# A change to a kernel

A Trainium2 kernel in raw Bass. Each change is traced through the code before it is run; then its result is given, and at the end why.

## The inputs

From the reference program:

~~~python
kernel_name = 'mk_decoder_postln_d1_seqx_r2_cdb7c6'
~~~

The reference program's inputs, by name, type and shape:

~~~text
x: float32 [4, 1024, 512]
ctx_1024: float32 [4, 1024, 512]
L0_attn_wq: float32 [512, 512]
L0_attn_bq: float32 [512]
L0_attn_wk: float32 [512, 512]
L0_attn_bk: float32 [512]
L0_attn_wv: float32 [512, 512]
L0_attn_bv: float32 [512]
L0_attn_wo: float32 [512, 512]
L0_attn_bo: float32 [512]
L0_attn_pw1: float32 [3, 256, 512]
L0_attn_pb1: float32 [3, 256]
L0_attn_pw2: float32 [3, 16, 256]
L0_attn_pb2: float32 [3, 16]
L0_attn_sw1: float32 [256, 512]
L0_attn_sb1: float32 [256]
L0_attn_sw2: float32 [3, 256]
L0_attn_sb2: float32 [3]
L0_xattn_W_Q: float32 [16, 512, 32]
L0_xattn_W_K: float32 [16, 512, 32]
L0_xattn_W_V: float32 [16, 512, 32]
L0_xattn_g_w: float32 [512, 512]
L0_xattn_g_b: float32 [512]
L0_xattn_out_w: float32 [512, 512]
L0_xattn_out_b: float32 [512]
L0_ffn_clip_x: float32 [1]
L0_ffn_clip_down: float32 [1]
L0_ffn_w_gate: float32 [1408, 512]
L0_ffn_w_up: float32 [1408, 512]
L0_ffn_w_down: float32 [512, 1408]
~~~

## The kernel

This version passes the check below. Parts that the changes do not touch are left out, as marked.

~~~python
from contextlib import ExitStack
import numpy as np
import concourse.bass as bass
from concourse import mybir
F32 = mybir.dt.float32
F16 = mybir.dt.float16
BF16 = mybir.dt.bfloat16
ALU = mybir.AluOpType
ACT = mybir.ActivationFunctionType
AXX = mybir.AxisListType.X
P = 128
B, L, D, H, HD = 4, 1024, 512, 16, 32
NT = L // P
I = 1408
# ... lines 15 to 17 left out
US = 1.0 / (XS * WS)
# ... lines 19 to 39 left out
        self.at, self.before, self.now, self.turn = {}, {}, [None] * n, {}
# ... lines 41 to 67 left out
class Phase:
# ... lines 69 to 75 left out
    def sb(self, n, shape, dt):
        return self.ctx.enter_context(self.nc.sbuf_tensor(f"{self.name}_{n}", shape, dt))
    def banks(self, n, k, dt=F32):
        return [self.ctx.enter_context(
            self.nc.psum_tensor(f"{self.name}_{n}{i}", [P, 512 if dt == F32 else 1024], dt)) for i in range(k)]
# ... lines 81 to 98 left out
    def put(self, engine, item, length, end=None, ok=None, begin=None, tail=0.17):
# ... lines 100 to 104 left out
        item, length, end, _, begin, tail = piece
# ... lines 106 to 157 left out
def attention_plan():
    flow = Flow()
    flow.alone = ("splitx", "nwlo")
    put, after = flow.put, flow.after
# ... lines 162 to 165 left out
    V, S, M, Q, W, R = [], [], [], [], [], []
# ... lines 167 to 181 left out
    def pe_item(stream, place, item, length, end, ok=None, begin=None, tail=0.25):
# ... lines 183 to 247 left out
    def maxima(u, j, qt, hf, place):
# ... lines 249 to 255 left out
        def end():
            done.add(("nm2", u))
            bank = ("maxend", u)
            def made():
                done.add(bank)
                put("ACT", bank, 0.75, lambda: (give_bank(bank), after(1.3, lambda: done.add(("neg", u)))),
                    lambda: not u or has(("neg", u - 1)))
            V.insert(0, (u, (bank, 0.1, made, lambda: bank_ok("maxend"), lambda: take_bank(bank), 0.25)))
# ... lines 264 to 393 left out
    def bias():
# ... lines 395 to 433 left out
    bias()
# ... lines 435 to 446 left out
    for b in range(B):
        u = 4 * b
        for qb, p0, k0 in ((1, 4.1, 0), (0, 4.5, 4)):
# ... lines 450 to 492 left out
def attention_phase(nc, A, x1d, share, keep, vr, cth, x1_out):
    ph = Phase(nc, "a")
    sb = ph.sb
    order, yields, num, adder, slots = attention_plan()
    bk, ob, pf, stage, on, xt, ctx = (slots[n] for n in ("bk", "ob", "pf", "stage", "on", "xt", "ctx"))
    eps = sb("eps", [P, 1], F32)
# ... lines 499 to 532 left out
    st, ag = sb("st", [P, 4, 6], F32), sb("ag", [P, 4, 2], F32)
    sd, rs, mr = sb("sd", [P, 4], F32), sb("rs", [P, 4], F32), sb("mr", [P, 4], F32)
# ... lines 535 to 540 left out
    bank, obank = ph.banks("mx", 7), ph.banks("o", 1)
# ... lines 542 to 556 left out
    w_hi, x_hi, qk_act, oc_act, p_exp, neg_act, o_hi, pol_act, sd_act, nw_hi = ph.sems(
        "w_hi x_hi qk_act oc_act p_exp neg_act o_hi pol_act sd_act nw_hi")
    w_lo, nw_lo, xm_dve, max_dve, nm2_dve, qk_lo, sum_dve, ri_dve, rr_dve, rt_dve, o_dve, wo_dve, bn_dve, ag_dve, rs_dve = ph.sems(
        "w_lo nw_lo xm_dve max_dve nm2_dve qk_lo sum_dve ri_dve rr_dve rt_dve o_dve wo_dve bn_dve ag_dve rs_dve")
# ... lines 561 to 569 left out
    def bank_of(key):
        return bank[bk.at[key]]
# ... lines 572 to 673 left out
    def scalar(act):
        w = Passed(act)
        for it in order["ACT"]:
# ... lines 677 to 749 left out
            elif kind == "qk":
# ... lines 751 to 753 left out
                if n == "q":
                    scale, bias = qsc[:, b, g:g + 1], qbi[:, b, g:g + 1]
                    w.wait_ge(pol_dve, 24 if b == 0 else 48)
                else:
                    scale, bias = US, bqk[:, 4 + g:5 + g]
# ... lines 759 to 763 left out
                act.activation(parts[n][0][:, cs], pb[:, :], ACT.Identity, bias=bias, scale=scale)
                act.activation(pb[:, :], pb[:, :], ACT.Identity, bias=bias, scale=scale).then_inc(qk_act, 1)
# ... lines 766 to 810 left out
            elif kind == "wonorm":
                w.wait_ge(eps_pool, 1)
                for k in range(4):
                    w.wait_ge(ag_dve, num[("wo", *key, k)])
                act.activation(sd[:, :], ag[:, :, 1], ACT.Sqrt, bias=eps[:, 0:1]).then_inc(sd_act, 1)
            elif kind == "woout":
# ... lines 817 to 819 left out
                act.activation(y[:, :], y[:, :], ACT.Identity, bias=mr[:, k:k + 1], scale=rs[:, k:k + 1]).then_inc(tn_act, 1)
    def vector(dve):
        w = Passed(dve)
        for it in order["DVE"]:
# ... lines 824 to 1014 left out
            elif kind == "wo":
# ... lines 1016 to 1022 left out
                if ahead:
                    w.wait_ge(sd_act, num[("wonorm", *ahead)])
                    w.wait_ge(rs_dve, 2 * num[("wonorm", *ahead)])
                w.wait_ge(wo_dve, num[it])
                dve.bn_stats(st[:, k, :], y[:, :]).then_inc(bn_dve, 1)
                w.wait_ge(bn_dve, num[it])
                dve.bn_aggr(ag[:, k, :], st[:, k, :]).then_inc(ag_dve, 1)
            elif kind == "wonorm":
                n, ahead = num[it], half_ahead(*key)
                w.wait_ge(sd_act, n)
                if ahead:
                    w.wait_ge(tn_act, num[("woout", *ahead, 3)])
                dve.reciprocal(rs[:, :], sd[:, :]).then_inc(rs_dve, 1)
                w.wait_ge(rs_dve, 2 * n - 1)
                dve.scalar_tensor_tensor(mr[:, :], ag[:, :, 0], -1.0, rs[:, :], ALU.mult, ALU.mult).then_inc(rs_dve, 1)
    def gpsimd(pool):
        w = Passed(pool)
        pool.memset(eps[:, :], EPS).then_inc(eps_pool, 1)
# ... lines 1041 to 1233 left out
def retention_plan():
    flow = Flow()
    flow.rank = RANK
    put, after = flow.put, flow.after
    pj = Slots(6)
# ... lines 1239 to 1256 left out
    def pe_item(stream, place, item, length, end, ok=None, begin=None, tail=0.25):
# ... lines 1258 to 1355 left out
    def scores(n, place):
# ... lines 1357 to 1368 left out
        def var():
            put("ACT", ("sd", *u), 1.6, lambda: put("DVE", ("ri", *u), 0.12, lambda: put("ACT", ("rx", *u), 0.53, lambda: put(
# ... lines 1371 to 1385 left out
    def out_tile(b, hf, k, places):
# ... lines 1387 to 1392 left out
        def out():
            give(("out", *key))
            done.add(("out", *key))
            k0, end = normed_with(b, hf, k)
            if k + 1 == end:
                put("ACT", ("norm", b, hf, k0), 0.6 if (b, hf) == HALVES[-1] else 2.8,
                    lambda: put("DVE", ("norm", b, hf, k0), 0.3, lambda: scale(k0, end)))
        def scale(k0, end):
            for i in range(k0, end):
# ... lines 1402 to 1405 left out
        def stored(i):
            done.add(("st", b, hf, i))
        loads.append((places[0] - 0.4, lambda: put("SP", ("y", *key), 0.5, lambda: after(3.5, landed), lambda: (b, hf) == (0, 0) or has(
            ("am", *HALVES[HALVES.index((b, hf)) - 1], k), ("st", *HALVES[HALVES.index((b, hf)) - 1], k)))))
# ... lines 1410 to 1493 left out
def retention_phase(nc, A, x1d, x2d, amax, share, keep, V, cth, x1_out, x1_end, xlast, xlast_out, wsc, wq):
    ph = Phase(nc, "r")
    sb = ph.sb
    order, num, pj, fstage, fint = retention_plan()
    eps = sb("eps", [P, 1], F32)
# ... lines 1499 to 1515 left out
    S = sb("S", [P, NT, 4, HD], F32)
# ... lines 1517 to 1527 left out
    st, ag = sb("st", [P, 4, 6], F32), sb("ag", [P, 4, 2], F32)
    sd, rs, mr = (sb(n, [P, 4], F32) for n in ("sd", "rs", "mr"))
# ... lines 1530 to 1532 left out
    bank, ret = ph.banks("pj", 6), ph.banks("rt", 2)
# ... lines 1534 to 1542 left out
    c_hi, v_act, kt_hi, x_hi, q_hi, g_act, sq_act, var_act, rx_act, z_hi, sd_act = ph.sems(
        "c_hi v_act kt_hi x_hi q_hi g_act sq_act var_act rx_act z_hi sd_act")
    c_lo, k_dve, kt_lo, s_dve, x_lo, shf_dve, q_dve, q_lo, a_dve, sqt_dve, var_dve, ri_dve, rt_dve, z_dve = ph.sems(
        "c_lo k_dve kt_lo s_dve x_lo shf_dve q_dve q_lo a_dve sqt_dve var_dve ri_dve rt_dve z_dve")
    o_dve, bn_dve, ag_dve, rs_dve, tn_act, am_dve = ph.sems("o_dve bn_dve ag_dve rs_dve tn_act am_dve")
# ... lines 1548 to 1646 left out
    def scalar(act):
        w = Passed(act)
        for it in order["ACT"]:
# ... lines 1650 to 1652 left out
            elif kind == "xnorm":
                w.wait_ge(init_pool, 1)
                w.wait_ge(xag_dve, 4)
                act.activation(xsd[:, :], xag[:, :, 1], ACT.Sqrt, bias=eps[:, 0:1]).then_inc(xsd_act, 1)
            elif kind == "xn":
                k = key[0]
                w.wait_ge(xrs_dve, 2)
                act.activation(xlast[k][:, :], xlast[k][:, :], ACT.Identity, bias=xmr[:, k:k + 1], scale=xrs[:, k:k + 1]
# ... lines 1661 to 1670 left out
            elif kind == "V":
# ... lines 1672 to 1674 left out
                act.activation(V[:, t, :], bank[pj.at[it]][:, :], ACT.Copy, scale=US).then_inc(v_act, 1)
            elif kind == "kt":
# ... lines 1677 to 1679 left out
                act.activation(kTh[:, :, t * P:(t + 1) * P], bank[pj.at[it]][:, :].rearrange("p (g s) -> p g s", g=4),
                               ACT.Copy).then_inc(kt_hi, 1)
            elif kind == "xT":
# ... lines 1683 to 1686 left out
                act.activation(xTh[:, :, k * P:(k + 1) * P], bank[pj.at[it]][:, :].rearrange("p (g s) -> p g s", g=4),
# ... lines 1688 to 1693 left out
            elif kind == "G":
# ... lines 1695 to 1699 left out
                act.activation(gate[n % 2][:, :], bank[pj.at[it]][:, :], ACT.Silu, bias=gb[:, g:g + 1], scale=US
# ... lines 1701 to 1706 left out
            elif kind == "sd":
# ... lines 1708 to 1711 left out
                act.activation(rv[:, 0, :], vs[:, :], ACT.Sqrt, bias=eps[:, 0:1], scale=1.0 / HD).then_inc(var_act, 1)
# ... lines 1713 to 1723 left out
            elif kind == "fround":
# ... lines 1725 to 1728 left out
                act.activation(fst[i][:, 0:wide], fst[i][:, 0:wide], ACT.Identity, bias=magic[:, 0:1], scale=fwr[:, scale_cols(key)]
                               ).then_inc(fround_act, 1)
            elif kind == "fint":
# ... lines 1732 to 1735 left out
                act.activation(fin[:, 0:wide], fst[fstage.at[key]][:, 0:wide], ACT.Copy, bias=-MAGIC).then_inc(fint_act, 1)
            elif kind == "fcopy":
                wide = P * ffn_blocks(key)
                w.wait_ge(fturn_mm, num[("fturn", *key)])
                act.activation(fst[fstage.at[key]][:, :].bitcast(BF16)[:, 0:wide],
                               bank[pj.at[("fturn", *key)]][:, :].bitcast(BF16)[:, 0:wide], ACT.Copy).then_inc(fcopy_act, 1)
            elif kind == "norm":
                b, hf, k0 = key
                end = normed_with(b, hf, k0)[1]
                w.wait_ge(init_pool, 1)
                w.wait_ge(ag_dve, num[("out", b, hf, end - 1)])
                act.activation(sd[:, k0:end], ag[:, k0:end, 1], ACT.Sqrt, bias=eps[:, 0:1]).then_inc(sd_act, 1)
            elif kind == "tn":
                b, hf, k = key
                w.wait_ge(rs_dve, 2 * num[("norm", b, hf, normed_with(b, hf, k)[0])])
                act.activation(yt[k][:, :], yt[k][:, :], ACT.Identity, bias=mr[:, k:k + 1], scale=rs[:, k:k + 1]
                               ).then_inc(tn_act, 1)
    def vector(dve):
        w = Passed(dve)
        for it in order["DVE"]:
            kind, key, n = it[0], it[1:], num[it]
            if kind == "xstats":
# ... lines 1758 to 1760 left out
                dve.bn_aggr(xag[:, k, :], xst[:, k, :]).then_inc(xag_dve, 1)
# ... lines 1762 to 1771 left out
            elif kind == "K":
                b, t = key
                pb = bank[pj.at[it]]
                pp = pb[:, :].rearrange("p (h i two) -> p h i two", two=2, i=16)
                mp = m2[:, :].rearrange("p (h i two) -> p h i two", two=2, i=16)
# ... lines 1777 to 1787 left out
            elif kind == "kt":
# ... lines 1789 to 1791 left out
                dve.tensor_tensor(kTl[:, :, ks], bank[pj.at[it]][:, :].rearrange("p (g s) -> p g s", g=4), kTh[:, :, ks],
                                  ALU.subtract).then_inc(kt_lo, 1)
            elif kind == "S":
# ... lines 1795 to 1797 left out
                new, kv = S[:, slot(b, t + 1), :, :], bank[pj.at[it]][:, 0:P].rearrange("p (g d) -> p g d", g=4)
# ... lines 1799 to 1807 left out
            elif kind == "xT":
# ... lines 1809 to 1811 left out
                dve.scalar_tensor_tensor(xTl[:, :, ks], bank[pj.at[it]][:, :].rearrange("p (g s) -> p g s", g=4), XS,
                                         xTh[:, :, ks], ALU.mult, ALU.subtract).then_inc(x_lo, 1)
            elif kind == "Q":
                b, hf, g = key
                pb = bank[pj.at[it]]
# ... lines 1817 to 1830 left out
            elif kind == "AD":
# ... lines 1832 to 1837 left out
                dve.tensor_tensor(AD[i % 2][j][:, :].rearrange("p (c n) -> p c n", c=4),
                                  bank[pj.at[it]][:, :].rearrange("p (c n) -> p c n", c=4),
# ... lines 1840 to 1864 left out
            elif kind == "out":
# ... lines 1866 to 1869 left out
                dve.scalar_tensor_tensor(y[:, :], bank[pj.at[it]][:, :], US, y[:, :], ALU.mult, ALU.add).then_inc(o_dve, 1)
                w.wait_ge(o_dve, n)
                dve.bn_stats(st[:, k, :], y[:, :]).then_inc(bn_dve, 1)
                w.wait_ge(bn_dve, n)
                dve.bn_aggr(ag[:, k, :], st[:, k, :]).then_inc(ag_dve, 1)
# ... lines 1875 to 1891 left out
            elif kind == "norm":
                b, hf, k0 = key
                end = normed_with(b, hf, k0)[1]
                w.wait_ge(sd_act, n)
                if b or hf:
                    w.wait_ge(tn_act, num[("tn", *half_before(b, hf), 3)])
                dve.reciprocal(rs[:, k0:end], sd[:, k0:end]).then_inc(rs_dve, 1)
                w.wait_ge(rs_dve, 2 * n - 1)
                dve.scalar_tensor_tensor(mr[:, k0:end], ag[:, k0:end, 0], -1.0, rs[:, k0:end], ALU.mult, ALU.mult
# ... lines 1901 to 1907 left out
    def gpsimd(pool):
        w = Passed(pool)
        pool.memset(eps[:, :], EPS).then_inc(init_pool, 1)
# ... lines 1911 to 1956 left out
    def tensor(pe):
# ... lines 1958 to 1964 left out
        for it in order["PE"]:
# ... lines 1966 to 1971 left out
            pb = bank[pj.at[work]] if work in pj.at else None
# ... lines 1973 to 2014 left out
            elif name == "A":
# ... lines 2016 to 2021 left out
                for cc in range(4):
                    ks, cs = slice((4 * hf + cc) * P, (4 * hf + cc + 1) * P), slice(cc * P, (cc + 1) * P)
                    for s, (u, v) in enumerate(((kTh, qh), (kTh, ql), (kTl, qh))):
                        for j in range(4):
                            js = slice(32 * j, 32 * j + 32)
                            m = pe.matmul(bank[pj.at[("AD", b, hf, g, j)]][:, cs], u[js, g, ks], v[i % 2][js, cs],
# ... lines 2028 to 2075 left out
def normed_rows(n, k):
    return (k, k + 1) if n == NB - 1 else (0, 4)
def ffn_plan():
    flow = Flow()
    flow.rank, flow.alone = FRANK, ("cast.d",)
    put, after = flow.put, flow.after
    pj, tr, xq, i8 = Slots(6), Slots(2), Slots(4), Slots(3)
# ... lines 2083 to 2089 left out
    def pe_item(stream, place, item, length, end, ok=None, begin=None, tail=0.25):
        stream.append((place, (item, length, end, ok, begin, tail)))
    def turned(src, place, ready):
# ... lines 2093 to 2097 left out
        def copied():
            tr.give(src)
            done.add(("copy", src))
        N.append((place - 0.12, lambda: integers(src, 512, ready, lambda: done.add(("whole", src)))))
        pe_item(T, place, ("turn", src), 0.24, made, lambda: room(tr) and has(("whole", src)), lambda: tr.take(src))
# ... lines 2103 to 2114 left out
    def row(m, k):
        ok = (lambda: m < 2 or has(("round", ("x", m - 2, k)))) if m < NB + 2 else (
            lambda: has(("upmm", NB - 1, IT - 1) if m < NB + 4 else ("st", m - NB - 4, k)))
# ... lines 2118 to 2148 left out
        for lo, end in ffn_pieces():
# ... lines 2150 to 2156 left out
    def down(n, k):
# ... lines 2158 to 2167 left out
        def stats():
            done.add(("stats", *key))
            k0, end = normed_rows(n, k)
            if has(*(("stats", n, i) for i in range(k0, end))):
                put("ACT", ("norm", n, k0), 0.3, lambda: put("DVE", ("norm", n, k0), 0.3, lambda: normed(k0, end),
                                                             lambda: n < 2 or has(("tn", n - 2, 3))))
        def normed(k0, end):
            done.add(("norm", n))
            for i in range(k0, end):
# ... lines 2177 to 2180 left out
        def stored(i):
            done.add(("st", n, i))
# ... lines 2183 to 2193 left out
        lo, end = ffn_pieces()[p]
# ... lines 2195 to 2210 left out
        put("DVE", (*key, 0), 0.6 if k else 0.15, T_first)
    def sdr():
        def made():
            done.add("sdrmm")
            put("DVE", ("sdr", 1), 0.6, out, lambda: has(("gatemm", 0, 0)))
        def out():
            pj.give(("sdr",))
            put("DVE", ("sdr", 2), 0.4, lambda: done.add("sdr"), lambda: has(("top", 1)))
        put("POOL", ("sdr", 0), 1.7, lambda: done.add("diag"))
        put("POOL", ("gsc",), 0.4, lambda: done.add("gsc"), lambda: has(("top", 0)))
        pe_item(T, -1.5, ("sdr",), 2.0, made, lambda: room(pj) and has("diag"), lambda: pj.take(("sdr",)))
    for i in range(3):
        done.add(("rfree", i))
        done.add(("sgfree", 0, i))
    flow.order["SP"] += [("gu", it) for it in range(IT)]
    flow.free["SP"] = 5.0
    for k in range(4):
        done.add(("rows", 0, k))
    for it in range(IT):
        after(3.0 + 1.3 * it, lambda it=it: done.add(("gu", it)))
    for c in range(4):
        loads.append((0.3 + 0.1 * c, lambda c=c: put("SP", ("d", c), 0.5, lambda: after(4.0, lambda: done.add(("d", c))))))
    put("ACT", ("init",), 1.4, lambda: None)
    top(0)
    sdr()
    for blk in range(NB):
        for k in range(4):
            turned(("x", blk, k), -0.99 + 0.001 * k if blk == 0 else blk - 0.6 + 0.08 * k,
                   lambda blk=blk, k=k: has(("rows", blk, k), ("top", 0)))
        if blk:
            loads.append((blk - 0.95 if blk > 1 else -0.5, lambda blk=blk: [row(blk, k) for k in range(4)]))
        for it in range(IT):
            block(blk, it)
    loads.append((NB - 0.7, lambda: [row(NB, k) for k in range(4)]))
    loads.append((NB - 0.3, lambda: [row(NB + 1, k) for k in range(4)]))
    loads.append((NB + 0.3, lambda: [row(NB + n, k) for n in (2, 3) for k in range(4)]))
    for p in range(len(ffn_pieces()) - 1):
        down_part(p)
    for n in range(NB):
        for k in range(4):
            down(n, k)
    def pick_pe():
        place = G[0][0] if G else 99
        for q in (loads, N):
            q.sort(key=lambda v: v[0])
            while q and q[0][0] <= place:
                q.pop(0)[1]()
        T.sort(key=lambda v: v[0])
        best = None
        for stream in (T, G):
            if stream and (best is None or stream[0][0] < best[0][0]):
                ok = stream[0][1][3]
                if ok is None or ok():
                    best = stream
        return best.pop(0)[1] if best else None
    flow.run(pick_pe)
    assert not (T or G or N or loads or any(flow.ready.values())), (T[:2], G[:2], N[:2], flow.ready)
    num = {}
    for e in flow.order:
        for it, n in numbered(flow.order[e]).items():
            assert num.setdefault(it, n) == n or it[0] == "top", it
    return flow.order, flow.yields, num, copier, caster, pj, tr, xq, i8
def ffn_phase(nc, A, x2d, hd, amax, wsc, wq, keep, out):
    ph = Phase(nc, "f")
    sb = ph.sb
    order, yields, num, copier, caster, pj, tr, xq, i8 = ffn_plan()
    identb, identf, ones, sig = keep.identb, keep.identf, keep.ones, keep.sig
    eps = sb("eps", [P, 1], F32)
    wgu, wd = sb("wgu", [P, IT, 8, P], BF16), sb("wd", [P, 4, IT, P], BF16)
    hs = [sb(f"h{i}", [P, IT, 512], F32) for i in range(KEEP)]
    hq = [sb(f"hq{i}", [P, IT, 512], BF16) for i in range(2)]
    sg = [sb(f"sg{i}", [P, 512], F32) for i in range(3)]
    spare = wgu[:, :, :, :].rearrange("p i k c -> p (i k c)").bitcast(F32)
    xr = [keep.lead[:, D * i:D * i + D] for i in range(4)] + keep.rows + [spare[:, D * i:D * i + D] for i in range(8)]
    xqb = [sb(f"xq{i}", [P, D], BF16) for i in range(4)]
    i8b = [sb(f"i8{i}", [P, 2, 512], mybir.dt.int8) for i in range(3)]
    xqT = [sb(f"xqT{i}", [P, 4, 512], BF16) for i in range(2)]
    hm = sb("hm", [P, NB * IT], F32)
    one = sb("one", [1, P], F32)
    scr = sb("scr", [P, 16], F32)
# ... lines 2291 to 2300 stand in the diff
    spilled, back_in = ph.sems("spill0 spill1 spill2"), ph.sems("back0 back1 back2")
    turn_mm, gate_mm, up_mm, top_mm, sdr_mm, d_mm = ph.sems("turn_mm gate_mm up_mm top_mm sdr_mm d_mm")
    round_act, cast_act, copy_act, silu_act, sd_act, tn_act = ph.sems(
        "round_act cast_act copy_act silu_act sd_act tn_act")
    top_dve, cast_dve, copy_dve, gsc_pool, h_dve = ph.sems(
        "top_dve cast_dve copy_dve gsc_pool h_dve")
    diag_pool, sdr_dve, r_dve, bn_dve, ag_dve, rs_dve = ph.sems("diag_pool sdr_dve r_dve bn_dve ag_dve rs_dve")
    init_pool, y_pool, peak_dve, ylast_dve = ph.sems("init_pool y_pool peak_dve ylast_dve")
    NGATED = NB * IT
    def place(blk):
        return KEEP - 2 + blk % 2 if blk in SPILL else blk - len(SPILL)
    def place_of(m, k):
        return 4 * (m % 2 if m < NB else m % 4) + k
    def arrived(m, k):
        if m < NB:
            return (keep.lead_in[k], 16) if m == 0 else (xr_in[place_of(m, k)], 16 * (m // 2 + m % 2))
        earlier = NB // 2 - 1 + m % 2 if m % 4 < 2 else 0
        return xr_in[place_of(m, k)], 16 * (earlier + (m - NB) // 4 + 1)
    def block_of(m):
        return m if m < NB else SECOND[m - NB]
    def end_of(src):
        return src[2] + 2 if src[2] else 1
    def source(src):
        if src[0] == "x":
            return xr[place_of(*src[1:])][:, :]
        return hs[src[1] % KEEP][:, src[2]:end_of(src), :]
    def byte(src):
        if src[0] == "x":
            return i8b[i8.at[src]][:, 0, :]
        return i8b[i8.at[src]][:, 0:end_of(src) - src[2], :]
    def integer(src):
        if src[0] == "h":
            return hq[src[1] % 2][:, src[2]:end_of(src), :]
        return xqb[xq.at[src]][:, :]
    def made_whole(src):
        return (cast_act if caster[src] == "cast.a" else cast_dve), num[(caster[src], src)]
    def place_free(w, src):
        if src[0] == "h":
            if src[1] >= 2:
                w.wait_ge(d_mm, num[("down", src[1] - 2, 3)])
        elif xq.before[src]:
            w.wait_ge(turn_mm, num[("turn", xq.before[src])])
    def target(src):
        return xqT[src[1] % 2][:, :, src[2] * P:(src[2] + 1) * P]
    def copied(src):
        kind = copier[src]
        return (copy_act if kind == "copy.a" else copy_dve), num[(kind, src)]
    def after(key):
        k = pj.before[key]
        if k is None:
            return init_pool, 0
        if k[0] == "gate":
            return silu_act, num[("gated", *k[1:])]
        if k[0] == "up":
            return h_dve, num[("gated", *k[1:])]
        if k[0] == "down":
            return r_dve, num[("residual", *k[1:])]
        return (sdr_dve, 1) if k[0] == "sdr" else (top_dve, 4 * k[1] + 3)
    def summed(m, k):
        return (ylast_dve, 1) if (m, k) == LASTROWS else (y_pool, num[("y", m, k)])
    def copy_free(w, src):
        if src[1] == 1:
            w.wait_ge(sdr_mm, 1)
        if src[1] >= 2:
            w.wait_ge(up_mm, num[("up", src[1] - 2, IT - 1)])
    def turned_bank(src):
        return tbank[tr.at[src]][:, :].rearrange("p (f t) -> p f t", f=4)
    def sync(sp):
        w = Passed(sp)
        for it in order["SP"]:
            kind, key = it[0], it[1:]
            if kind == "rows":
                m, k = key
                i, r0 = place_of(m, k), block_of(m) * 512 + k * P
                if m == 1:
                    for j in range(4):
                        w.wait_ge(keep.x2_out[j], 16 * len(HALVES))
                if 2 <= m < NB + 2:
                    w.wait_ge(round_act, num[("round", ("x", m - 2, k))])
                elif m >= NB + 4:
                    w.wait_ge(out_done[i], 16)
                elif m >= NB + 2:
                    w.wait_ge(up_mm, NGATED)
                sp.dma_start(xr[i][:, :], x2d[r0:r0 + P, :]).then_inc(xr_in[i], 16)
            elif kind == "gu":
                i = key[0]
                sp.dma_start(wgu[:, i, :, :], wq["gu"][i]).then_inc(gu_in[i], 16)
            elif kind == "d":
                c = key[0]
                sp.dma_start(wd[:, c, :, :], wq["d"][c]).then_inc(d_in[c], 16)
            elif kind == "spill":
                blk = key[0]
                w.wait_ge(h_dve, num[("gated", blk, IT - 1)])
                w.wait_ge(peak_dve, num[("peak", blk, IT - 1)])
                sp.dma_start(hd[blk], hs[place(blk)][:, :, :]).then_inc(spilled[blk], 16)
            elif kind == "back":
                m = key[0]
                for lo, _ in ffn_pieces():
                    w.wait_ge(round_act, num[("round", ("h", m, lo))])
                w.wait_ge(spilled[SPILL[m]], 16)
                sp.dma_start(hs[m][:, :, :], hd[SPILL[m]]).then_inc(back_in[m], 16)
            elif kind == "tn":
                m, k = key
                i, r0 = place_of(NB + m, k), SECOND[m] * 512 + k * P
                w.wait_ge(tn_act, num[it])
                sp.dma_start(out[r0:r0 + P, :], xr[i][:, :]).then_inc(out_done[i], 16)
        for i in range(16):
            w.wait_ge(out_done[i], 16 * (NB // 4))
    def scalar(act):
        w = Passed(act)
        for it in order["ACT"]:
            kind, key, n = it[0], it[1:], num[it]
            if kind == "init":
                act.activation(scr[:, 0:2], sig[:, :], ACT.Silu)
            elif kind == "round":
                src = key[0]
                if i8.before[src]:
                    w.wait_ge(*made_whole(i8.before[src]))
                if src[0] == "x":
                    m, k = src[1:]
                    w.wait_ge(*arrived(m, k))
                    w.wait_ge(top_dve, 4)
                    r = scr[:, 8:9]
                else:
                    m = src[1]
                    w.wait_ge(top_dve, 8)
                    if m >= KEEP:
                        w.wait_ge(back_in[m - KEEP], 16)
                    r = scr[:, 9:10]
                act.activation(byte(src), source(src), ACT.Copy, scale=r).then_inc(round_act, 1)
            elif kind == "cast.a":
                src = key[0]
                w.wait_ge(round_act, num[("round", src)])
                place_free(w, src)
                act.activation(integer(src), byte(src), ACT.Copy).then_inc(cast_act, 1)
            elif kind == "copy.a":
                src = key[0]
                w.wait_ge(turn_mm, num[("turn", src)])
                copy_free(w, src)
                act.activation(target(src), turned_bank(src), ACT.Copy).then_inc(copy_act, 1)
            elif kind == "gated":
                blk, i = key
                w.wait_ge(gate_mm, n)
                w.wait_ge(gsc_pool, 2)
                if n > 3:
                    w.wait_ge(h_dve, n - 3)
                act.activation(sg[(n - 1) % 3][:, :], bank[pj.at[("gate", *key)]][:, :], ACT.Silu, scale=gsc[:, i:i + 1]
                               ).then_inc(silu_act, 1)
            elif kind == "norm":
                m, k0 = key
                end = normed_rows(m, k0)[1]
                c, e = 4 * (m % 2) + k0, 4 * (m % 2) + end
                w.wait_ge(init_pool, 1)
                for k in range(k0, end):
                    w.wait_ge(ag_dve, num[("stats", m, k)])
                if m >= 2:
                    w.wait_ge(rs_dve, 2 * num[("norm", m - 2, 0)])
                act.activation(sd[:, c:e], ag[:, c:e, 1], ACT.Sqrt, bias=eps[:, 0:1]).then_inc(sd_act, 1)
            elif kind == "tn":
                m, k = key
                c, i = 4 * (m % 2) + k, place_of(NB + m, k)
                w.wait_ge(rs_dve, 2 * num[("norm", m, normed_rows(m, k)[0])])
                act.activation(xr[i][:, :], xr[i][:, :], ACT.Identity, bias=mr[:, c:c + 1], scale=rs[:, c:c + 1]
                               ).then_inc(tn_act, 1)
    def vector(dve):
        w = Passed(dve)
        for it in order["DVE"]:
            kind, key, n = it[0], it[1:], num[it]
            if kind == "top":
                k, step = key
                pb = bank[pj.at[("top", k)]]
                if step == 0:
                    if k:
                        w.wait_ge(peak_dve, NGATED)
                    dve.tensor_reduce(scr[:, 10 + k:11 + k], hm[:, :] if k else amax[:, :], AXX, ALU.max).then_inc(top_dve, 1)
                elif step == 1:
                    w.wait_ge(top_mm, 2 * k + 1)
                    dve.tensor_reduce(one[:, 0:1], pb[0:1, 0:P], AXX, ALU.max).then_inc(top_dve, 1)
                else:
                    w.wait_ge(top_mm, 2 * k + 2)
                    dve.scalar_tensor_tensor(scr[:, 6 + k:7 + k], sig[:, k:k + 1], 1.0 / QMAX, pb[:, 256:257],
                                             ALU.mult, ALU.mult).then_inc(top_dve, 1)
                    w.wait_ge(top_dve, 4 * k + 3)
                    dve.reciprocal(scr[:, 8 + k:9 + k], scr[:, 6 + k:7 + k]).then_inc(top_dve, 1)
            elif kind == "cast.d":
                src = key[0]
                w.wait_ge(round_act, num[("round", src)])
                place_free(w, src)
                dve.tensor_copy(integer(src), byte(src)).then_inc(cast_dve, 1)
            elif kind == "copy.d":
                src = key[0]
                w.wait_ge(turn_mm, num[("turn", src)])
                copy_free(w, src)
                dve.tensor_copy(target(src), turned_bank(src)).then_inc(copy_dve, 1)
            elif kind == "gated":
                blk, i = key
                bi = place(blk)
                w.wait_ge(up_mm, n)
                w.wait_ge(silu_act, n)
                w.wait_ge(gsc_pool, 2)
                if blk == 2:
                    w.wait_ge(spilled[0], 16)
                elif blk == 6:
                    w.wait_ge(spilled[2], 16)
                elif blk == 7:
                    w.wait_ge(spilled[1], 16)
                dve.scalar_tensor_tensor(hs[bi][:, i, :], bank[pj.at[("up", *key)]][:, :], usc[:, i:i + 1],
                                         sg[(n - 1) % 3][:, :], ALU.mult, ALU.mult).then_inc(h_dve, 1)
            elif kind == "peak":
                blk, i = key
                w.wait_ge(h_dve, n)
                dve.tensor_reduce(hm[:, blk * IT + i:blk * IT + i + 1], hs[place(blk)][:, i, :], AXX, ALU.max,
                                  apply_absolute_value=True).then_inc(peak_dve, 1)
            elif kind == "sdr":
                if key[0] == 1:
                    w.wait_ge(sdr_mm, 1)
                    dve.tensor_copy(sdr[:, :], bank[pj.at[("sdr",)]][:, :]).then_inc(sdr_dve, 1)
                else:
                    w.wait_ge(sdr_dve, 1)
                    w.wait_ge(top_dve, 7)
                    dve.tensor_scalar(sdr[:, :], sdr[:, :], scr[:, 7:8], None, ALU.mult).then_inc(sdr_dve, 1)
            elif kind == "residual":
                w.wait_ge(d_mm, num[("down", *key)])
                w.wait_ge(sdr_dve, 2)
                if n > 3:
                    w.wait_ge(y_pool, n - 3)
                dve.tensor_tensor(sg[(NGATED + n - 1) % 3][:, :], bank[pj.at[("down", *key)]][:, :], sdr[:, :], ALU.mult
                                  ).then_inc(r_dve, 1)
            elif kind == "ylast":
                i = place_of(NB + key[0], key[1])
                w.wait_ge(r_dve, num[("residual", *key)])
                w.wait_ge(*arrived(NB + key[0], key[1]))
                dve.tensor_tensor(xr[i][:, :], xr[i][:, :], sg[(NGATED + 4 * NB - 1) % 3][:, :], ALU.add).then_inc(ylast_dve, 1)
            elif kind == "stats":
                m, k = key
                c = 4 * (m % 2) + k
                w.wait_ge(*summed(m, k))
                if n > 4:
                    w.wait_ge(ag_dve, n - 4)
                dve.bn_stats(st[:, k, :], xr[place_of(NB + m, k)][:, :]).then_inc(bn_dve, 1)
                w.wait_ge(bn_dve, n)
                if m >= 2:
                    w.wait_ge(sd_act, num[("norm", m - 2, 0)])
                    w.wait_ge(rs_dve, 2 * num[("norm", m - 2, 0)])
                dve.bn_aggr(ag[:, c, :], st[:, k, :]).then_inc(ag_dve, 1)
            elif kind == "norm":
                m, k0 = key
                c, e = 4 * (m % 2) + k0, 4 * (m % 2) + normed_rows(m, k0)[1]
                w.wait_ge(sd_act, n)
                if m >= 2:
                    w.wait_ge(tn_act, num[("tn", m - 2, 3)])
                dve.reciprocal(rs[:, c:e], sd[:, c:e]).then_inc(rs_dve, 1)
                w.wait_ge(rs_dve, 2 * n - 1)
                dve.scalar_tensor_tensor(mr[:, c:e], ag[:, c:e, 0], -1.0, rs[:, c:e], ALU.mult, ALU.mult
                                         ).then_inc(rs_dve, 1)
    def gpsimd(pool):
        w = Passed(pool)
        pool.memset(eps[:, :], EPS).then_inc(init_pool, 1)
        for it in order["POOL"]:
            kind, key, n = it[0], it[1:], num[it]
            if it in yields:
                w.wait_ge(cast_dve, num[yields[it]])
            if kind == "sdr":
                pool.tensor_tensor(diag.rearrange("p (i c) -> p i c", i=4), identf[:, :].unsqueeze(1).broadcast_to([P, 4, P]),
                                   wsc[:, 2 * IT:2 * IT + 4].unsqueeze(2).broadcast_to([P, 4, P]), ALU.mult).then_inc(diag_pool, 1)
            elif kind == "gsc":
                w.wait_ge(top_dve, 3)
                for i, to in enumerate((gsc, usc)):
                    pool.tensor_tensor(to[:, :], wsc[:, 0:2 * IT].rearrange("p (i two) -> p i two", two=2)[:, :, i],
                                       scr[:, 6:7].broadcast_to([P, IT]), ALU.mult).then_inc(gsc_pool, 1)
            elif kind == "y":
                m, k = key
                i = place_of(NB + m, k)
                w.wait_ge(r_dve, n)
                w.wait_ge(*arrived(NB + m, k))
                pool.tensor_tensor(xr[i][:, :], xr[i][:, :], sg[(NGATED + n - 1) % 3][:, :], ALU.add).then_inc(y_pool, 1)
    def tensor(pe):
        w = Passed(pe)
        for it in order["PE"]:
            kind, key, n = it[0], it[1:], num[it]
            if kind == "top":
                k, step = key
                pb = bank[pj.at[("top", k)]]
                if step == 0:
                    w.wait_ge(*after(("top", k)))
                    w.wait_ge(top_dve, 4 * k + 1)
                    pe.transpose(pb[0:1, 0:P], scr[:, 10 + k:11 + k], identf[:, :]).then_inc(top_mm, 1)
                else:
                    w.wait_ge(top_dve, 4 * k + 2)
                    pe.matmul(pb[:, 256:257], ones[0:1, :], one[:, 0:1], start=True, stop=True).then_inc(top_mm, 1)
            elif kind == "turn":
                src = key[0]
                w.wait_ge(*made_whole(src))
                if tr.before[src]:
                    w.wait_ge(*copied(tr.before[src]))
                for f in range(4):
                    m = pe.transpose(tbank[tr.at[src]][:, f * P:(f + 1) * P], xqb[xq.at[src]][:, f * P:(f + 1) * P],
                                     identb[:, :])
                m.then_inc(turn_mm, 1)
            elif kind in ("gate", "up"):
                blk, i = key
                for k in range(4):
                    w.wait_ge(*copied(("x", blk, k)))
                w.wait_ge(gu_in[i], 16)
                w.wait_ge(*after(it))
                k0, made = (0, gate_mm) if kind == "gate" else (4, up_mm)
                for k in range(4):
                    m = pe.matmul(bank[pj.at[it]][:, :], wgu[:, i, k0 + k, :], xqT[blk % 2][:, k, :],
                                  start=(k == 0), stop=(k == 3))
                m.then_inc(made, 1)
            elif kind == "sdr":
                w.wait_ge(*after(it))
                w.wait_ge(diag_pool, 1)
                for i in range(4):
                    m = pe.matmul(bank[pj.at[it]][:, i * P:(i + 1) * P], ones[:, :], diag[:, i * P:(i + 1) * P],
                                  start=True, stop=True)
                m.then_inc(sdr_mm, 1)
            elif kind == "part":
                lo, end = ffn_pieces()[key[0]]
                w.wait_ge(*made_whole(("h", 0, lo)))
                for c in range(4):
                    w.wait_ge(d_in[c], 16)
                for k in range(4):
                    if lo == 0:
                        w.wait_ge(*after(("down", 0, k)))
                    for i in range(lo, end):
                        pe.matmul(bank[pj.at[("down", 0, k)]][:, :], hq[0][:, i, k * P:(k + 1) * P], wd[:, :, i, :],
                                  start=(i == 0), stop=False, skip_group_check=True)
            elif kind == "down":
                m, k = key
                if m:
                    w.wait_ge(*after(it))
                for c in range(4):
                    w.wait_ge(d_in[c], 16)
                for i in range(0 if m else ffn_pieces()[-1][0], IT):
                    w.wait_ge(*made_whole(("h", m, piece_start(i))))
                    mm = pe.matmul(bank[pj.at[it]][:, :], hq[m % 2][:, i, k * P:(k + 1) * P], wd[:, :, i, :],
# ... lines 2638 to 2642 left out
        sb = lambda n, shape, dt: ctx.enter_context(nc.sbuf_tensor(n, shape, dt))
# ... lines 2644 to 2733 left out
~~~

## The check

Each version is built for the chip and then run in the instruction-level simulator with its race detector on. The run must end, and the outputs must be finite and agree with the reference within bounds. A version can fail by a data race, a semaphore race, a deadlock, NaN or inf, wrong values, a read of memory that it has not written, or a refusal by the build. The simulator fills memory that was never written with NaN and refuses most reads of bytes that still belong to an earlier tile.

## Change 1, to the kernel above

~~~diff
--- before.py
+++ after.py
@@ -2291,10 +2291,11 @@
     sdr = sb("sdr", [P, D], F32)
     diag = flat(xqT[1]).bitcast(F32)[:, 0:D]
     gsc, usc = sb("gsc", [P, IT], F32), sb("usc", [P, IT], F32)
-    st, ag = sb("st", [P, 4, 6], F32), sb("ag", [P, 8, 2], F32)
+    st = sb("st", [P, 4, 6], F32)
     sd, rs, mr = sb("sd", [P, 8], F32), sb("rs", [P, 8], F32), sb("mr", [P, 8], F32)
-    bank = ph.banks("pj", 6)
-    tbank = [b[:, 0:512] for b in ph.banks("tr", 2, BF16)]
+    bank, turns = ph.banks("pj", 6), ph.banks("tr", 2, BF16)
+    tbank = [b[:, 0:512] for b in turns]
+    ag = turns[0][:, 512:544].bitcast(F32).rearrange("p (m two) -> p m two", two=2)
     xr_in, out_done = [ph.sem(f"xr_in{i}") for i in range(16)], [ph.sem(f"out{i}") for i in range(16)]
     gu_in = [ph.sem(f"gu{i}_in") for i in range(IT)]
     d_in = [ph.sem(f"d{i}_in") for i in range(4)]
~~~

### Trace

1. The diff has one hunk, in `ffn_phase`.
- `ag` is no longer an SBUF tensor `[P, 8, 2]`; `st` stays in SBUF.
- The two BF16 banks `tr0` and `tr1` get the name `turns`; `tbank` is still columns 0:512 of each.
- `ag` becomes a F32 view of `turns[0][:, 512:544]`, in PSUM bank `tr0`. No semaphore, wait or instruction changes.

2. Shape and bytes. `banks` makes a BF16 bank `[P, 1024]`, 2048 bytes, one bank. `tbank[0]` covers bytes 0 to 1023. Columns 512:544 are 32 BF16 elements, bytes 1024 to 1087, which is 16 F32 values, rearranged to `[P, 8, 2]`. That equals the old shape, with `c = 4 * (m % 2) + k` running 0 to 7. The start, byte 1024, is a multiple of 4. The view is inside the bank and disjoint from the transposes' bytes. The PSUM count stays 6 + 2 = 8 banks.

3. Are the operands legal?
- `dve.bn_aggr(ag[:, c, :], st[:, k, :])` is a VectorE write of F32 into PSUM. The Trainium skill, "PSUM — Partial Sum Buffer", allows VectorE writes of 4-byte dtypes.
- `act.activation(sd[:, c:e], ag[:, c:e, 1], ACT.Sqrt, ...)` is a ScalarE read of PSUM, element-aligned.
- `dve.scalar_tensor_tensor(mr[:, c:e], ag[:, c:e, 0], -1.0, rs[:, c:e], ...)` has one PSUM tensor input, with `rs` in SBUF, which is the permitted maximum.
- `gpsimd` and `sync` never name `ag`.
No refusal follows from these lines.

4. Is `ag` written before it is read? ACT `norm` waits `ag_dve` for every `k in range(k0, end)`. DVE `norm` waits `sd_act` at `n`, which follows those waits. Each column read was written by `bn_aggr` under the new name.

5. Do the transposes of `tr0` meet `ag`? Bank `tr0` is written by PE `turn` and read by `copy.a` or `copy.d`, only for sources `("x", blk, k)`. The last gate and up matmuls wait `copied(("x", blk, k))` for all four `k`. DVE `gated` waits `up_mm`; `peak` waits `h_dve`; `top` with `k = 1` waits `peak_dve` at `NGATED`. ACT `round` of an `h` source waits `top_dve` 8; `down` waits `made_whole(("h", ...))`; `residual` waits `d_mm`; `y` waits `r_dve`; `stats` waits `summed(m, k)`. This semaphore chain puts every transpose and copy ahead of the first `bn_aggr`, so TensorE and the copies are closed off from `ag`.

6. The new hazard is between ScalarE and VectorE. All eight slots of `ag` now share one bank across 128 partitions. The same skill page states that two different engines on one bank and quadrant at once collide, even at disjoint columns and even read against read, and that guarding must go by bank. The existing waits guard by column only.

7. Trip m = 0. ACT `("norm", 0, 0)` reads `ag[:, 0:4, 1]` after `ag_dve` reaches `num[("stats", 0, 3)]`. DVE `("norm", 0, 0)` waits `sd_act`, so that read-read pair is ordered. Is `("stats", 1, 0)`, writing `ag[:, 4, :]`, ordered with the Sqrt? Its `sd_act` wait stands under `if m >= 2:` and is skipped. It is ordered only if DVE `("norm", 0, 0)` happens to precede it in `order["DVE"]`. The planner's `Flow` is left out, so that order cannot be run by hand. A middle trip is the same: `("stats", m, k)` waits only the `norm` of `m - 2`, while ACT may read the columns of `m - 1`.

8. Reverse direction, middle trip. DVE `("norm", m)` reads `ag[:, c:e, 0]`; ACT `("norm", m + 1)` waits `ag_dve` of later `stats` and `rs_dve` only for `m - 1`. Again nothing is written for the adjacent block.

9. Last trip, m = NB − 1. `normed_rows` returns `(k, k + 1)`, so there are four separate norms. ACT `("norm", m, 0)` reads one slot, waiting `ag_dve` only for row 0. DVE `("stats", m, 1)` writes the next slot, waiting `sd_act` only for `m - 2`. DVE `("norm", m, 0)` reads the bank while ACT `("norm", m, 1)` waits neither `rs_dve` of row 0 nor anything after it, unless row 0's norm is queued before row 1's `bn_aggr`. Freedom from overlap needs the DVE queue to alternate strictly stats, norm, stats, norm over all rows. No printed condition in `stats()` or in the `put` of `norm` demands that, and DVE `norm` is only put after the ACT item's 0.3 has elapsed, leaving room for a ready `stats`.

10. Weighing. Build legality, first writes and the TensorE side close. The ScalarE Sqrt and the VectorE `bn_aggr` or `mr` read share bank `tr0` with no bank-level wait in steps 7 to 9. It depends on the planned order, but one unlucky placement among many trips suffices. The forecast is a PSUM bank conflict reported as a data race, ahead of any wrong value.

Verdict before the run: it fails with a data race (chance of passing: 17 in 100).

### Result

The version failed with a data race.

~~~text
PsumBankConflict: PSUM bank conflict (core 0): DVE WRITE(f_tr0) and the earlier Activation READ(f_tr0) both use PSUM bank 6, partitions 0-31, and nothing orders them: the earlier instruction is Activation instruction #1772 and engine DVE is only synchronized with Activation instructions through #1770.
Prior Instruction I-26566 : ACT Activation wait:S[f_ag_dve]>=4 out=[dt.float32@f_sd_set:[[8, 128], [1, 4]]] in=[dt.float32@f_tr0_set+257:[[512, 128], [2, 4]], dt.float32@f_eps_set:[[1, 128], [1, 1]], 1, 0] func=ActivationFunctionType.Sqrt  update:S[f_sd_act]++1
Current Instruction I-27339 : DVE BNStatsAggregate wait:S[f_bn_dve]>=5 out=[dt.float32@f_tr0_set+264:[[512, 128], [1, 2]]] in=[dt.float32@f_st_set:[[24, 128], [1, 6]]]  update:S[f_ag_dve]++1
~~~

## Trying a fix

Step 7 found it: I-26566 is the Sqrt of norm (0, 0), and I-27339 is bn_aggr of stats (1, 0), slot 4 at word 264, with its sd_act wait skipped. Odd blocks need bank tr1, and step 9's split norms of the last block need joining.

~~~diff
--- before.py
+++ after.py
@@ -2075,5 +2075,5 @@
     return max(0, i - 1 + i % 2)
 def normed_rows(n, k):
-    return (k, k + 1) if n == NB - 1 else (0, 4)
+    return (0, 4)
 def ffn_plan():
     flow = Flow()
@@ -2296,5 +2296,5 @@
     bank, turns = ph.banks("pj", 6), ph.banks("tr", 2, BF16)
     tbank = [b[:, 0:512] for b in turns]
-    ag = turns[0][:, 512:544].bitcast(F32).rearrange("p (m two) -> p m two", two=2)
+    ag = [b[:, 512:528].bitcast(F32).rearrange("p (m two) -> p m two", two=2) for b in turns]
     xr_in, out_done = [ph.sem(f"xr_in{i}") for i in range(16)], [ph.sem(f"out{i}") for i in range(16)]
     gu_in = [ph.sem(f"gu{i}_in") for i in range(IT)]
@@ -2457,5 +2457,5 @@
                 if m >= 2:
                     w.wait_ge(rs_dve, 2 * num[("norm", m - 2, 0)])
-                act.activation(sd[:, c:e], ag[:, c:e, 1], ACT.Sqrt, bias=eps[:, 0:1]).then_inc(sd_act, 1)
+                act.activation(sd[:, c:e], ag[m % 2][:, k0:end, 1], ACT.Sqrt, bias=eps[:, 0:1]).then_inc(sd_act, 1)
             elif kind == "tn":
                 m, k = key
@@ -2535,5 +2535,4 @@
             elif kind == "stats":
                 m, k = key
-                c = 4 * (m % 2) + k
                 w.wait_ge(*summed(m, k))
                 if n > 4:
@@ -2544,8 +2543,9 @@
                     w.wait_ge(sd_act, num[("norm", m - 2, 0)])
                     w.wait_ge(rs_dve, 2 * num[("norm", m - 2, 0)])
-                dve.bn_aggr(ag[:, c, :], st[:, k, :]).then_inc(ag_dve, 1)
+                dve.bn_aggr(ag[m % 2][:, k, :], st[:, k, :]).then_inc(ag_dve, 1)
             elif kind == "norm":
                 m, k0 = key
-                c, e = 4 * (m % 2) + k0, 4 * (m % 2) + normed_rows(m, k0)[1]
+                end = normed_rows(m, k0)[1]
+                c, e = 4 * (m % 2) + k0, 4 * (m % 2) + end
                 w.wait_ge(sd_act, n)
                 if m >= 2:
@@ -2553,5 +2553,5 @@
                 dve.reciprocal(rs[:, c:e], sd[:, c:e]).then_inc(rs_dve, 1)
                 w.wait_ge(rs_dve, 2 * n - 1)
-                dve.scalar_tensor_tensor(mr[:, c:e], ag[:, c:e, 0], -1.0, rs[:, c:e], ALU.mult, ALU.mult
+                dve.scalar_tensor_tensor(mr[:, c:e], ag[m % 2][:, k0:end, 0], -1.0, rs[:, c:e], ALU.mult, ALU.mult
                                          ).then_inc(rs_dve, 1)
     def gpsimd(pool):
~~~

Each bank now serves blocks of one parity, so the existing sd_act and rs_dve waits on block m - 2 order both directions. One norm per block waits for all four stats, which also closes the last block. The PSUM count stays at eight and no wait is added. Joining the last norms changes the planned order of the tail; a left-out line that relies on the split is the remaining risk. Chance of passing: 88 in 100.

The patched version passed the check.

The run confirms that one bank per block parity, with all last rows normed together, leaves no unordered pair (not run on a chip). The split cures the reported fault. The joining adds order: row 0's Sqrt now waits for all four `stats`, giving up their overlap. "need joining" was a guess at the left-out `Flow`. `ag` stays in PSUM, now in two banks.

## Why change 1 failed

The rule that decides the case comes from the Trainium skill, "PSUM — Partial Sum Buffer": two engines on one bank and quadrant need ordering, even at disjoint columns. Before the change these lines touched disjoint SBUF slots, 0:4 and 4:8, where waits on block `m - 2` sufficed.

A chip could be harmed too: by that page, an overlap in time raises `PSUM_COLLISION`. The page's measurements have colliding readers mostly getting wrong data, and a write that collides only with a read landing intact (not run).

The trace in hindsight. Steps 6 and 7 decided it: step 7 named the exact pair. Step 7's "ordered only if" and step 9's "needs the DVE queue to alternate strictly" are too strong: any VectorE wait that reaches a later ScalarE instruction, such as the `round_act` wait of `cast.d`, would also order a Sqrt before a `bn_aggr`. For the reported pair no such wait reached far enough. Step 8's "nothing is written for the adjacent block" is too strong as well: the `ag_dve` wait of ACT `("norm", m + 1)` orders its read after DVE `("norm", m)` where that item stands before `("stats", m + 1, 3)` in the DVE queue, and so does the `rs_dve` wait of an ACT `("tn", m, k)` that stands before the Sqrt in the ACT queue.

Steps 7 to 9 rested on the left-out `Flow` and part of `down`. The message settles step 7: DVE `("norm", 0, 0)` does not precede that `bn_aggr`. The patched version's separate banks remove step 8's pair. Step 9's "leaving room for a ready `stats`" stays a guess: the first run stopped at the pair of step 7, and the patched version has one norm in the last block, so neither run tests whether the split norms would have met an unordered `bn_aggr`.

To carry over. When a buffer whose slots are double-buffered by column moves from SBUF into one PSUM bank, list every TensorE, ScalarE and VectorE access to that bank. Check that the waits, together with each engine's queue order, order each cross-engine pair that shares a bank and quadrant, including first trips where an `if m >= 2:` skips the wait.
